# A change to a kernel

A Trainium2 kernel in Tile. Each change is traced through the code before it is run; then its result is given, and at the end why.

## The inputs

The reference program's inputs, by name, type and shape:

~~~text
x: float32 [2, 1024, 256]
ctx_1024: float32 [2, 77, 256]
mask_BxS2_bf1: bool [2, 77]
mask_Bx1x1xS2_ik0: int32 [2, 1, 1, 77]
L0_attn_Wq: float32 [256, 256]
L0_attn_Wk: float32 [256, 256]
L0_attn_Wv: float32 [256, 256]
L0_attn_Wo: float32 [256, 256]
L0_attn_W_down_kv: float32 [256, 64]
L0_attn_W_up_k: float32 [64, 256]
L0_attn_W_up_v: float32 [64, 256]
L0_xattn_Wq: float32 [256, 256]
L0_xattn_bq: float32 [256]
L0_xattn_Wk: float32 [256, 256]
L0_xattn_bk: float32 [256]
L0_xattn_Wv: float32 [256, 256]
L0_xattn_bv: float32 [256]
L0_xattn_Wo: float32 [256, 256]
L0_xattn_bo: float32 [256]
L0_ffn_w1: float32 [1024, 256]
L0_ffn_b1: float32 [1024]
L0_ffn_w2: float32 [256, 1024]
L0_ffn_b2: float32 [256]
L1_attn_Wq: float32 [256, 256]
L1_attn_bq: float32 [256]
L1_attn_Wk: float32 [256, 256]
L1_attn_bk: float32 [256]
L1_attn_Wv: float32 [256, 256]
L1_attn_bv: float32 [256]
L1_attn_Wo: float32 [256, 256]
L1_attn_bo: float32 [256]
L1_attn_random_matrix: float32 [16, 64]
L1_xattn_Wq: float32 [256, 256]
L1_xattn_bq: float32 [256]
L1_xattn_Wk: float32 [256, 256]
L1_xattn_bk: float32 [256]
L1_xattn_Wv: float32 [256, 256]
L1_xattn_bv: float32 [256]
L1_xattn_Wo: float32 [256, 256]
L1_xattn_bo: float32 [256]
L1_ffn_Wg: float32 [256, 8]
L1_ffn_bg: float32 [8]
L1_ffn_W1: float32 [8, 256, 1024]
L1_ffn_b1: float32 [8, 1024]
L1_ffn_W2: float32 [8, 1024, 256]
L1_ffn_b2: float32 [8, 256]
~~~

## The kernel

This version passes the check below. Parts that the changes do not touch are left out, as marked.

~~~python
import math
from contextlib import ExitStack, nullcontext
import concourse.bass as bass
import concourse.tile as tile
from concourse import mybir
from concourse.masks import make_identity
from concourse._compat import with_exitstack
F32 = mybir.dt.float32
F32R = mybir.dt.float32r
BF16 = mybir.dt.bfloat16
U8 = mybir.dt.uint8
I32 = mybir.dt.int32
# ... lines 13 to 15 left out
PSUM = bass.MemoryType.PSUM
P = 128
B, S, D = 2, 1024, 256
H, HD = 16, 16
SK = 77
SKE = 78
FF = 1024
NE = 8
NM = 64
KC = D // P
TPB = S // P
NT = B * TPB
BLK = 512
TPN = BLK // P
NBLK = S // BLK
NBIG = (2 * S * B + NE * (P - 1)) // (2 * P)
NSLOT = NBIG + NE
NCS = 2 * NBIG + NE
NFC = FF // P
BIGS, SMALLS = 17, 4
NG = 4
GP = 4
# ... lines 38 to 45 stand in the diff
FP = 1
NHID = 1
NQT = 4
NH = 6
# ... lines 50 to 70 left out
def decoder_kernel(ctx: ExitStack, tc: tile.TileContext, a: dict, out: bass.AP):
    nc = tc.nc
    const = ctx.enter_context(tc.tile_pool(name="const", bufs=1))
    xpool = ctx.enter_context(tc.tile_pool(name="x", bufs=1))
    dram = ctx.enter_context(tc.tile_pool(name="dram", bufs=1, space=bass.MemoryType.DRAM))
# ... lines 76 to 94 left out
    ones = const.tile([P, P], F32, tag="ones", name="ones")
    nc.gpsimd.memset(ones, 1.0)
# ... lines 97 to 102 left out
    def stacks_pool():
        sta_ctx = ExitStack()
        sta = sta_ctx.enter_context(tc.tile_pool(name="sta", bufs=1, side="right"))
        return sta_ctx, [
            sta.tile([P, 2, NBLK, 2, BLK], F32R, tag=f"kst{r}", name=f"kst{r}")
            for r in range(KR)
        ]
    sta_ctx, kst = stacks_pool()
    with ExitStack() as ph:
        wp = ph.enter_context(tc.tile_pool(name="a0w", bufs=1))
        tw = ph.enter_context(tc.tile_pool(name="a0t", bufs=2))
        qps = {
            r: ph.enter_context(tc.tile_pool(name=f"a0q{r}", bufs=1)) for r in (1, 2, 0)
# ... lines 116 to 121 left out
        ps_e = ph.enter_context(tc.tile_pool(name="a0e", bufs=2, space=PSUM))
# ... lines 123 to 140 left out
        RQ, RK = 3 * HD + 1, 3 * HD
        qst = {}
        one = ptp.tile([P, 1024], F32, tag="pT", name="one")[:, :BLK]
        nc.gpsimd.memset(one[:1], 1.0)
        for r in (1, 2, 0):
            qst[r] = qps[r].tile([P, 2, 2, 2, BLK], F32R, tag=f"qst{r}", name=f"qst{r}")
        for t in (kst[0], qst[0], qst[1], kst[1], qst[2]):
            nc.gpsimd.memset(t.bitcast(F32), 0.0)
        for t in kst:
            for s in range(2):
                nc.sync.dma_start(
# ... lines 152 to 154 left out
                    in_=one[:1].unsqueeze(1).to_broadcast([1, 4 * NBLK, BLK]),
                )
        qd, kd, vas = [], [], []
        for b in range(B):
            qd.append(dram.tile([H, RQ, NBLK, 2, BLK], F32, tag=f"qd{b}", name=f"qd{b}"))
            kd.append(dram.tile([H, RK, NBLK, 2, BLK], F32, tag=f"kd{b}", name=f"kd{b}"))
# ... lines 161 to 178 left out
        def prep_jobs(b, mvr, how):
# ... lines 180 to 182 left out
            def norm(i):
                if i % TPN == 0:
                    xTs[i // TPN] = tw.tile([P, KC, BLK], F32, tag="xT", name="xT")
                xT = xTs[i // TPN]
# ... lines 187 to 252 left out
        def load_k(b, g, n=None):
            t = kst[(b * NG + g) % KR]
            src = kd[b][4 * g : 4 * g + 4].rearrange("(a s) r n v t -> s r a n v t", s=2)
# ... lines 256 to 260 left out
        units = [(b, g, n) for b in range(B) for g in range(NG) for n in range(NBLK)]
        def load_q(u):
            b, g, n = units[u]
            t = qst[u % QR]
            src = qd[b][4 * g : 4 * g + 4, :, n].rearrange("(a s) r v t -> s r a v t", s=2)
# ... lines 266 to 308 left out
        def exp_job(u, step, j):
            b, g, n = units[u]
            p, s = divmod(j, 2)
            ps = ps_e.tile([P, 2, 512], F32, tag="e", name="e")
# ... lines 313 to 351 left out
        def pv_job(u, step, i):
# ... lines 353 to 356 left out
            if step < 2:
                kt = (1 - n) * TPN + 2 * step + i
                src, dst = slice(i * 512, (i + 1) * 512), slice(0, 512)
            else:
# ... lines 361 to 363 left out
                src, dst = ((slice(0, cut), slice(0, cut)),
# ... lines 365 to 472 left out
        def maxima(k):
            for _ in range(k):
# ... lines 475 to 477 left out
        def add_maxima(u):
            if u < len(units):
                todo.extend(lambda m=m: max_job(u, *m) for m in MAXES)
                todo.append(lambda: max_end(u))
# ... lines 482 to 487 left out
        while late:
# ... lines 489 to 492 left out
        for u in range(len(units) + 1):
            if u < len(units):
                b, g, n = units[u]
                if u + 2 < len(units):
                    load_q(u + 2)
                if n == 0 and u + 2 < len(units):
                    load_k(*units[u + 2][:2])
                add_maxima(u + 2)
                if u == 0:
                    how.update(psum=psum_later, queue=nc.gpsimd, sub=nc.vector)
                    late += [
                        lambda n=n, w=w, qk=qk: qk(w, 1, n) for n in range(NBLK) for w in (1, 0)
                    ]
                    norm, lat, qk, vals = prep_jobs(1, st1, how)
                    for k in range(NBLK):
                        late += [lambda i=i: norm(i) for i in range(k * TPN, (k + 1) * TPN)]
                        late.append(lambda k=k: lat(k))
# ... lines 510 to 513 left out
                for step in range(STEPS):
# ... lines 515 to 526 left out
                    if step == 1 and u:
# ... lines 528 to 532 left out
                        if u == len(units) - 1:
# ... lines 534 to 540 left out
            else:
                while pend:
                    pend.pop(0)()
                while late:
                    late.pop(0)()
                norm_job(u - 1)
                for i in range(TPN, TPB):
                    proj_job(B - 1, i, psum_last)
        am = small.tile([P, 2, B * KC, 1], F32, tag="am", name="am")
# ... lines 550 to 552 left out
        for c in range(B * KC):
# ... lines 554 to 558 left out
        nc.vector.tensor_reduce(top, pm[:1, : 8 * B * KC], AX.X, ALU.max)
# ... lines 560 to 562 left out
    def layers(sta_ctx, kst, general):
# ... lines 564 to 566 left out
        wk_ctx = ctx.enter_context(ExitStack())
# ... lines 568 to 575 left out
        hots_all = const2.tile([P, B * NBLK, 2, TPN, NE], BF16, tag="hots", name="hots")
# ... lines 577 to 579 left out
        got = {}
        def run(job):
            for _ in job:
                pass
        def staged(units, *stages):
# ... lines 585 to 591 stand in the diff
            at = [0.0] * len(parts)
            live = list(range(len(parts)))
            while live:
                for i in sorted(live, key=lambda i: at[i]):
# ... lines 596 to 600 left out
                    if cost is not None:
                        at[i] += cost
# ... lines 603 to 606 left out
        def rsqrt(v, k):
            y = small2.tile([P, k], F32, tag="rs_y", name="rs_y")
            got["rsqrt"] = nc.gpsimd.tensor_tensor(y, v, minus_half[:, :k], ALU.pow)
            return y
        def layernorm(tiles, put, after=None):
            k = len(tiles)
            mv = small2.tile([P, k, 2], F32, tag="mv", name="mv")
            for i, t in enumerate(tiles):
# ... lines 615 to 631 left out
            if after:
                stages.append((lambda i: after(tiles[i]), 0.5))
            yield from staged(range(k), *stages)
        def general_attention():
            with ExitStack() as ph:
# ... lines 637 to 646 left out
                def layernorm_T(b, pool, tag):
                    blocks = [pool.tile([P, KC, BLK], F32, tag=tag, name=tag) for _ in range(NBLK)]
                    def put(t, xn):
# ... lines 650 to 654 left out
                        nc.any.tensor_copy(
                            blocks[n][:, :, j * P : (j + 1) * P],
                            pt[:, : KC * P].rearrange("p (c t) -> p c t", c=KC),
                        )
                    run(layernorm(range(b * TPB, (b + 1) * TPB), put))
                    return blocks
# ... lines 661 to 672 left out
                def softmax_out(t, pv, w):
                    pv3 = pv[:, : H * HA].rearrange("p (h e) -> p h e", e=HA)
                    rden = small2.tile([P, H, 1], F32, tag="rden", name="rden")
                    nc.vector.reciprocal(rden, pv3[:, :, HD:HA])
                    o = wp.tile([P, H, HD], F32, tag="o", name="o", bufs=2)
                    nc.vector.tensor_tensor(o, pv3[:, :, :HD], rden.to_broadcast([P, H, HD]), ALU.mult)
                    project_out(t, o.rearrange("p h e -> p (h e)"), w)
                for b in range(B):
# ... lines 681 to 696 left out
                qp = ph.enter_context(tc.tile_pool(name="a0q", bufs=2))
# ... lines 698 to 703 left out
                def a0_scores(qz, kT, i, h):
                    g, j = divmod(h, GP)
                    ps = big()
# ... lines 707 to 756 left out
                for k in range(2):
                    qz = kvp.tile([P, NG, GP, QT * P], F32, tag=f"qz{k}", name=f"qz{k}")
                    nc.gpsimd.memset(qz, 0.0)
                    qzs.append(qz)
                def a0_queries(xT, k):
                    n, j = divmod(k * QT, TPN)
                    for g in range(NG):
                        pm = mm()
                        for c in range(KC):
                            nc.tensor.matmul(
                                pm[:, : QT * P],
                                lhsT=wq[:, c, g * P : (g + 1) * P],
                                rhs=xT[n][:, c, j * P : (j + QT) * P],
# ... lines 770 to 777 left out
                for b in range(B):
                    xT = layernorm_T(b, qp, "xT")
                    kT = kvp.tile([P, NG, S], F32, tag="kT", name="kT")
                    va = kvp.tile([P, TPB, H, HA], F32, tag="va", name="va")
                    nc.gpsimd.memset(va[:, :, :, HD:HA], 1.0)
                    for n in range(NBLK):
                        kvT = kvp.tile([P, KC, BLK], F32, tag="kvT", name="kvT")
                        for m in range(KC):
                            pm = mm()
                            for w_i, w in enumerate((wk, wv)):
                                for c in range(KC):
                                    nc.tensor.matmul(
                                        pm,
                                        lhsT=w[:, c, m * P : (m + 1) * P],
                                        rhs=xT[n][:, c, :],
# ... lines 793 to 796 left out
                        latT = qp.tile([NM, BLK], F32, tag="latT", name="latT")
# ... lines 798 to 804 left out
                        for g in range(NG):
# ... lines 806 to 809 left out
                            nc.any.tensor_copy(kT[:, g, n * BLK : (n + 1) * BLK], pm)
# ... lines 811 to 820 left out
                    a0_queries(xT, 0)
                    ahead = []
                    units = [(i, h) for i in range(TPB) for h in range(H)]
                    LOOK = 2
                    pv = None
                    for u in range(len(units) + LOOK):
                        if u < len(units):
                            i, h = units[u]
                            k = i // QT
                            if h == 0 and i % QT == 0 and (k + 1) * QT < TPB:
                                a0_queries(xT, k + 1)
                            ahead.append(a0_scores(qzs[k % 2], kT, i, h))
                        if u >= LOOK:
                            i, h = units[u - LOOK]
# ... lines 835 to 839 left out
                            if h == H - 1:
                                pending.append((b * TPB + i, pv))
                    flush()
        if general:
            with tc.tile_pool(name="act2", bufs=2) as act2:
# ... lines 845 to 850 stand in the diff
        ctxT = load_w(const3, "ctxT", B * SK)
        mask0 = const3.tile([P, B * SK], U8, tag="mask0", name="mask0")
        nc.sync.dma_start(out=mask0, in_=a["mask0"].to_broadcast([P, B * SK]))
        mask1 = const3.tile([P, B * SK], I32, tag="mask1", name="mask1")
        nc.sync.dma_start(out=mask1, in_=a["mask1"].to_broadcast([P, B * SK]))
        nc.sync.dma_start(out=rows, in_=a["rows"].to_broadcast([P, NROW]))
        ps_ones = [
            wk_ctx.enter_context(tc.tile_pool(name=f"ps_one{k}", bufs=k, space=PSUM))
            for k in (2, 3)
        ]
        ps_acc = wk_ctx.enter_context(tc.tile_pool(name="ps_acc", bufs=2, space=PSUM))
        ps_sum = wk_ctx.enter_context(tc.tile_pool(name="ps_sum", bufs=1, space=PSUM))
        wk_p = wk_ctx.enter_context(tc.tile_pool(name="wk", bufs=2))
        wts = wk_ctx.enter_context(tc.tile_pool(name="wts", bufs=1))
        fw_ctx = wk_ctx.enter_context(ExitStack())
        fw = fw_ctx.enter_context(tc.tile_pool(name="ffw", bufs=2))
        def layernorm_T(b, n, r_bias):
            yield from take("xT")
            xT = wk_0.tile([P, KC, BLK], F32, tag="xT", name="xT")
            t0 = b * TPB + n * TPN
            def put(t, xn):
# ... lines 872 to 874 left out
                nc.scalar.copy(
                    xT[:, :, (t - t0) * P : (t - t0 + 1) * P],
# ... lines 877 to 879 left out
            yield from layernorm(range(t0, t0 + TPN), put)
            return xT
# ... lines 882 to 884 left out
        def one(dt=F32, width=512):
            k = one_turn[0]
            one_turn[0] += 1
            pool = ps_ones[k >= EARLY_ONES and k % 5 >= 2]
            return pool.tile([P, width], dt, tag="one", name="one")
        def acc():
            return ps_acc.tile([P, 512], F32, tag="acc", name="acc")
# ... lines 892 to 912 stand in the diff
                for b in range(B)
            ]
        def split_out(dst, m, y):
            yh = wk_0.tile([P, BLK], F32R, tag="y", name="yh", bufs=NY)
            nc.scalar.copy(yh, y.bitcast(F32))
            nc.gpsimd.tensor_tensor(y, y.bitcast(F32), yh.bitcast(F32), ALU.subtract)
            for r, v in enumerate((yh, yh, y)):
# ... lines 920 to 931 stand in the diff
            return free[kind].pop(0)
        def head_rows(w, m, xT, bias_col, scale, dst):
            pm = one()
            for c in range(KC):
                nc.tensor.matmul(
                    pm, lhsT=w[:, c, m * P : (m + 1) * P], rhs=xT[:, c, :],
# ... lines 938 to 942 left out
        def values_out(pm, va, k, r_bv):
            nc.vector.tensor_tensor(
                va[:k, : H * HA].rearrange("p (h e) -> p h e", e=HA)[:, :, :HD],
# ... lines 946 to 949 left out
        def evacuate(pv):
            oT = wk_p.tile([P, BLK], F32, tag="oT", name="oT")
            nc.scalar.copy(oT, pv)
            return oT
        def finish(oT, o, g, floor):
            pm = one()
            for qt in range(TPN):
                nc.tensor.transpose(
                    pm[:, qt * P : (qt + 1) * P], oT[:, qt * P : (qt + 1) * P], ident
# ... lines 959 to 966 left out
            nc.vector.tensor_tensor(
                o[:, :, 64 * g : 64 * g + 64].rearrange("p q (j d) -> p q j d", d=HD),
                pm4[:, :, :, :HD],
                rden.to_broadcast([P, TPN, 4, HD]),
                ALU.mult,
            )
        def project(b, n, o, w):
# ... lines 974 to 992 left out
            yield from staged(range(TPN), (turn, 0.3), (multiply, 0.9))
        xq = scratch("xq", HR + 2)
        def xattn_prep(l, mask_raw):
            c_bk, c_neg, r_bv = ((C_BK0, C_NEG0, R_BV0), (C_BK1, C_NEG1, R_BV1))[l]
            NP, K2 = H // 2, B * SK
            def some(dt, name):
                if l:
                    return wk_p.tile([P, BLK], dt, tag="pT", name=name, bufs=NPT)
# ... lines 1001 to 1006 stand in the diff
                    else wk_0.tile([P, NP * P], F32, tag="xT", name="wkd")
                )
                nc.sync.dma_start(out=w, in_=a[f"x{l}_wkd"][c * P : (c + 1) * P, :])
                wkd.append(w)
# ... lines 1011 to 1021 left out
            for b in range(B):
                ks = wk_0.tile([P, H, P], F32R, tag="ks", name="ks")
                nc.gpsimd.memset(ks.bitcast(F32), 0.0)
                nc.vector.tensor_copy(
                    ks[:, :, SK:], cols[:, C_PAD : C_PAD + 1].unsqueeze(2).to_broadcast([P, H, P - SK])
                )
                kss.append(ks)
            for lo in range(0, NP, 3):
# ... lines 1030 to 1043 left out
                nc.vector.tensor_tensor(
                    y, pm[:, :width].rearrange("p (a k) -> p a k", k=K2),
                    cols[:, c_bk + lo : c_bk + hi].unsqueeze(2).to_broadcast(sh), ALU.add,
                )
                nc.gpsimd.tensor_tensor(y, y, mk[:, 0:1, :].to_broadcast(sh), ALU.mult)
                nc.gpsimd.tensor_tensor(y, y, mk[:, 1:2, :].to_broadcast(sh), ALU.add)
                yh = part(F32R, "kyh")
                nc.scalar.mul(yh, y, cols[:, C_SEL : C_SEL + 1])
                for b in range(B):
                    for s in range(2):
                        r, bs = slice(64 * s, 64 * s + 64), slice(b * SK, (b + 1) * SK)
                        nc.vector.tensor_tensor(
# ... lines 1056 to 1061 stand in the diff
                for c in range(KC):
                    nc.tensor.matmul(
                        pm[:SK, :D], lhsT=ctxT[:, c, b * SK : (b + 1) * SK], rhs=wv[:, c, :],
                        start=(c == 0), stop=(c == KC - 1),
                    )
                va = wk_0.tile([P, VW], F32, tag="va", name="va", bufs=4)
# ... lines 1068 to 1075 stand in the diff
            sta_ctx.close()
            pool = w2_ctx.enter_context(tc.tile_pool(name="w2a", bufs=1, side="right"))
            raw_w2(pool, 0)
            got["rt"] = rt_ctx.enter_context(tc.tile_pool(name="rt", bufs=1, side="right"))
            route_constants()
        def raw_w2(pool, k):
            hi, lo = (
                pool.tile([P, NE * W2], F32R, tag=f"w2{nm}{k}", name=f"w2{nm}{k}") for nm in "hl"
            )
            w2.append((hi, lo))
# ... lines 1086 to 1094 left out
        def split_w2(k, at, engine):
            hi, lo = (t[:, at : at + 512] for t in w2[k])
            nc.scalar.copy(hi, lo.bitcast(F32))
            engine.tensor_tensor(lo, lo.bitcast(F32), hi.bitcast(F32), ALU.subtract)
        def xattn(l, b, n, ws, kv):
            wq, wo = ws
            ks, va = kv
            c_bq = (C_BQ0, C_BQ1)[l]
            r_bo = (R_BO0, R_BO1)[l]
            def queries():
                xT = yield from layernorm_T(b, n, r_bo)
                for m in range(KC):
                    y = wk_0.tile([P, BLK], F32R, tag="y", name="yl", bufs=NY)
                    head_rows(wq, m, xT, c_bq, 0.25, y.bitcast(F32))
                    split_out(xq[b][n], m, y)
                    yield 1.8
                free["xT"].append(None)
            def maxima(q):
                mx = wk_p.tile([P, TPN, H, 1], F32, tag="xmx", name="xmx")
                for qt in range(TPN):
                    for lo, hi in ((0, 3), (3, 6), (6, 8)):
                        ps = one()
# ... lines 1117 to 1123 stand in the diff
                            )
                        nc.vector.tensor_reduce(
                            mx[:, qt, 2 * lo : 2 * hi, :],
                            ps[:, : 2 * (hi - lo) * SKE].rearrange("p (h k) -> p h k", k=SKE),
# ... lines 1128 to 1132 left out
                for qt in range(TPN):
                    nc.tensor.transpose(pm[:H, qt * P : (qt + 1) * P], mx[:, qt, :, 0], ident)
                mh, ml = (
                    wk_0.tile([P, BLK], F32R, tag="y", name=nm, bufs=NY)[:H] for nm in ("mh", "ml")
                )
                mf = ml.bitcast(F32)
                nc.vector.tensor_scalar(mf, pm[:H, :], -1.0, None, ALU.mult)
                nc.vector.tensor_copy(mh, mf)
                nc.vector.tensor_tensor(ml, mf, mh.bitcast(F32), ALU.subtract)
# ... lines 1142 to 1148 stand in the diff
                pts, pvs = {}, {}
                def weigh(g):
# ... lines 1151 to 1157 stand in the diff
                        pts[h] = pt
                def sum_up(g):
                    pv = acc()
                    for j in range(4):
# ... lines 1162 to 1167 left out
                yield from staged(
# ... lines 1169 to 1172 left out
            yield from queries()
            yield from take("heads")
            q = yield from take("stack")
            if any(q is t for t in blank):
                blank[:] = [t for t in blank if t is not q]
                fill_ones(q)
            stack_in(q, xq[b][n])
            yield W_STACK
# ... lines 1181 to 1186 stand in the diff
                    load_w2()
            yield from project(b, n, o, wo)
            free["heads"].append(None)
        def ffn_weights():
            wq_, means = [], []
            for name, rows_n, width in (("f_w1", D, FF), ("f_w2", FF, D)):
                C = rows_n // P
# ... lines 1194 to 1199 stand in the diff
                        in_=a[name][i * hc * P : (i + 1) * hc * P].rearrange("(c p) n -> p c n", p=P),
                    )
                    s = small2.tile([P, 1], F32, tag="asum", name="asum")
                    nc.vector.tensor_reduce(s, w, AX.X, ALU.add, apply_absolute_value=True)
                    parts.append(w)
                    sums.append(s)
                    yield 2.2
                pm = one()
                for i in range(2):
                    nc.tensor.matmul(
                        pm[:, :1], lhsT=ones, rhs=sums[i], start=(i == 0), stop=(i == 1)
                    )
                mean = fw.tile([P, 1], F32, tag=f"mean_{name}", name=f"mean_{name}", bufs=1)
                nc.vector.tensor_scalar(mean, pm[:, :1], 1.0 / (D * FF), 1e-5, ALU.mult, ALU.max)
                means.append(mean)
                rmean = small2.tile([P, 1], F32, tag="rmean", name="rmean")
                nc.vector.reciprocal(rmean, mean)
                wt = fw.tile([P, C, width], BF16, tag=f"q_{name}", name=f"q_{name}", bufs=1)
                for i in range(2):
                    w = parts[i]
                    nc.vector.tensor_scalar(w, w, rmean, MAGIC, ALU.mult, ALU.add)
                    nc.vector.tensor_scalar(w, w, MAGIC, 1.0, ALU.subtract, ALU.min)
                    nc.vector.tensor_scalar(
# ... lines 1223 to 1228 stand in the diff
        def ffn(tiles, wq_, means):
            w1q, w2q = wq_
            K = len(tiles)
            def rms(ssq, width):
# ... lines 1233 to 1235 left out
            def stats(src, width, ssq, amax, i):
                sq = fw.tile([P, FF], BF16, tag="sq", name="sq", bufs=1)
                nc.scalar.activation(
                    sq[:, :width], src, AF.Square, accum_out=ssq[:, i : i + 1]
                )
                nc.vector.tensor_reduce(
                    amax[:, i : i + 1], src, AX.X, ALU.max, apply_absolute_value=True
# ... lines 1243 to 1250 left out
            def units(amax, r, k):
# ... lines 1252 to 1254 left out
                nc.gpsimd.tensor_tensor(unit, unit, means[k].to_broadcast([P, K]), ALU.mult)
                return unit
            def quantized_T(src, sc, width, k):
                C = width // P
                nc.vector.tensor_scalar(src, src, sc, MAGIC, ALU.mult, ALU.add)
                q = fw.tile([P, width], BF16, tag=f"q{k}", name=f"q{k}")
                nc.vector.tensor_scalar(q, src, MAGIC, None, ALU.subtract)
# ... lines 1262 to 1264 left out
                qT = fw.tile([P, C, P], BF16, tag=f"q{k}T", name=f"q{k}T", bufs=(NQT, 2)[k])
# ... lines 1266 to 1270 left out
            def put(t, xn):
                stats(xn, D, ssq, amax, len(xns))
                xns.append(xn)
                add_row(t, R_FB2)
            yield from layernorm(tiles, put)
            sc1 = scales(amax)
            unit1 = units(amax, rms(ssq, D), 0)
            yield 1.0
            hs, qTs = {}, {}
            ssq2 = small2.tile([P, K], F32, tag="ssq2", name="ssq2")
            amax2 = small2.tile([P, K], F32, tag="amax2", name="amax2")
# ... lines 1282 to 1287 stand in the diff
                    ps = one()
                    for c in range(KC):
                        nc.tensor.matmul(
                            ps, lhsT=qT[:, c, :], rhs=w1q[:, c, c2 * 512 : (c2 + 1) * 512],
                            start=(c == 0), stop=(c == KC - 1),
                        )
                    nc.vector.scalar_tensor_tensor(
                        h[:, c2 * 512 : (c2 + 1) * 512], ps, unit1[:, i : i + 1],
                        rows[:, R_FB1 + c2 * 512 : R_FB1 + (c2 + 1) * 512], ALU.mult, ALU.add,
                    )
            yield from staged(range(K), (first, 0.6))
            yield from take("hidden")
            yield from staged(range(K), (up, 1.4))
# ... lines 1301 to 1303 left out
                stats(hs[i], FF, ssq2, amax2, i)
                yield 1.2
            sc2 = scales(amax2)
            unit2 = units(amax2, rms(ssq2, FF), 1)
# ... lines 1308 to 1313 stand in the diff
                for c in range(NFC):
                    nc.tensor.matmul(
                        pm[:, :D], lhsT=qT[:, c, :], rhs=w2q[:, c, :],
                        start=(c == 0), stop=(c == NFC - 1),
                    )
                t = tiles[i]
                nc.vector.scalar_tensor_tensor(
                    xs[t], pm[:, :D], unit2[:, i : i + 1], xs[t], ALU.mult, ALU.add
# ... lines 1322 to 1327 stand in the diff
            e = wk_p.tile([P, BLK], F32, tag="pT", name="fe", bufs=NPT)
            feature_turn[0] ^= 1
            if feature_turn[0]:
                nc.scalar.activation(e, ps, AF.Relu, scale=-1.0)
                nc.scalar.activation(e, e, AF.Exp, scale=-1.0)
            else:
                nc.vector.tensor_scalar(e, ps, 0.0, None, ALU.min)
                nc.scalar.activation(e, e, AF.Exp)
            nc.vector.scalar_tensor_tensor(dst, ps, 0.0, e, ALU.max, ALU.add)
        sums_of, kv_of, started = {}, {}, set()
        def weigh_values(kvp):
            kvT = wk_p.tile([P, BLK], F32, tag="pT", name="kvT", bufs=NPT).rearrange(
# ... lines 1340 to 1353 left out
            nc.scalar.copy(kv.rearrange("p g m -> p (g m)"), pm)
            return kv
        def linear_attention(b, n, ws):
            wq, wk, wv, wo = ws
# ... lines 1358 to 1363 stand in the diff
            for w, c_b, dst in ((wk, C_ABK, kT), (wq, C_ABQ, (qT[:, 0, :], qT[:, 1, :]))):
                for m in range(KC):
                    head_rows(w, m, xT, c_b, 1.0, dst[m])
                    yield 1.8
            while n and (b, n - 1) not in sums_of:
                yield None
            if not n:
                yield from take("sums")
# ... lines 1372 to 1374 left out
            def keys(u):
                j, half = u
                if not half:
                    pm = one()
                    for c in range(KC):
                        nc.tensor.matmul(
                            pm[:, :D], lhsT=xT[:, c, j * P : (j + 1) * P], rhs=wv[:, c, :],
# ... lines 1382 to 1386 left out
                ps = one()
                nc.tensor.matmul(
                    ps, lhsT=kT[half][:, j * P : (j + 1) * P], rhs=rm, start=True, stop=True
                )
                kfs[u] = wk_p.tile([P, BLK], F32, tag="pT", name="kfe", bufs=NPT)
                features(kfs[u], ps)
            def sums(u):
# ... lines 1394 to 1412 left out
            yield from staged(
                [(j, half) for j in range(TPN) for half in range(2)], (keys, 1.4), (sums, 0.5)
            )
            free["xT"].append(None)
            sums_of[b, n] = True
            if n == NBLK - 1:
                kv_of[b] = weigh_values(kvp)
                free["sums"].append(None)
            while b not in kv_of:
                yield None
            kv = kv_of[b]
            yield from take("heads")
            o = wk_p.tile([P, TPN, D], F32, tag="o", name="o")
            qfs, pvs = {}, {}
            def queries(g):
                for k in range(2):
                    ps = one()
                    nc.tensor.matmul(
                        ps, lhsT=rm[:, (2 * g + k) % 4 * P : ((2 * g + k) % 4 + 1) * P],
                        rhs=qT[:, g // 2, :], start=True, stop=True,
                    )
                    qfs[g, k] = wk_p.tile([P, BLK], F32, tag="pT", name="qfe", bufs=NPT)
                    features(qfs[g, k], ps)
# ... lines 1436 to 1441 left out
                    )
                pvs[g] = evacuate(pv)
            yield from staged(
# ... lines 1445 to 1455 stand in the diff
            SH = [P, TPN, NE]
            g = small2.tile(SH, F32, tag="g", name="g")
            t0 = b * TPB + n * TPN
            hots = hots_all[:, b * NBLK + n]
# ... lines 1460 to 1467 left out
            def score(t):
                xT = xTs.pop(t)
                pm = one()
                for c in range(KC):
                    nc.tensor.matmul(
                        pm[:, :NE], lhsT=xT[:, c, :], rhs=wg[:, c, :],
# ... lines 1474 to 1478 left out
            yield from layernorm(range(t0, t0 + TPN), put, score)
            if len(ends) == B * NBLK - 1:
# ... lines 1481 to 1485 left out
            nc.vector.tensor_tensor(g, g, top.to_broadcast(SH), ALU.subtract)
# ... lines 1487 to 1489 left out
            for k in range(2):
# ... lines 1491 to 1493 left out
                nc.vector.tensor_tensor(rank, g, best.to_broadcast(SH), ALU.is_equal)
                nc.vector.scalar_tensor_tensor(
                    rank, rank, -float(NE), eidx.to_broadcast(SH), ALU.mult, ALU.add
# ... lines 1497 to 1499 left out
                nc.vector.tensor_tensor(h, rank, first.to_broadcast(SH), ALU.is_equal)
# ... lines 1501 to 1507 left out
            nc.vector.tensor_tensor(
                share, share, total.unsqueeze(1).to_broadcast([P, 2, TPN, 1]), ALU.mult
# ... lines 1510 to 1514 left out
            nc.vector.tensor_tensor(
                share, share, tot.unsqueeze(1).to_broadcast([P, 2, TPN, 1]), ALU.mult,
            )
            hw = small2.tile([P, 2, TPN, NE], F32, tag="hw", name="hw", bufs=1)
            nc.gpsimd.tensor_tensor(
                hw, hots, share.to_broadcast([P, 2, TPN, NE]), ALU.mult
# ... lines 1521 to 1524 left out
            got["gw"] = nc.gpsimd.dma_start(
# ... lines 1526 to 1529 left out
        def route_constants():
            rt = got["rt"]
            pidx = got["pidx"] = rt.tile([P, 1, P], F32, tag="pidx", name="pidx")
            nc.gpsimd.iota(pidx.bitcast(I32), pattern=[[0, 1], [1, P]], base=0, channel_multiplier=0)
            nc.vector.tensor_copy(pidx, pidx.bitcast(I32))
            p1 = got["p1"] = rt.tile([P, 1], F32, tag="p1", name="p1")
            nc.gpsimd.iota(p1.bitcast(I32), pattern=[[0, 1]], base=1, channel_multiplier=1)
            nc.vector.tensor_copy(p1, p1.bitcast(I32))
            tidx = got["tidx"] = rt.tile([P, NT, 1], BF16, tag="tidx", name="tidx")
            nc.vector.tensor_copy(tidx, pidx[:, 0, :NT].unsqueeze(2))
            tri = got["tri"] = rt.tile([P, P], BF16, tag="tri", name="tri")
            nc.vector.tensor_copy(tri, ones)
# ... lines 1542 to 1545 left out
            ones_h = got["ones_h"] = rt.tile([P, P], BF16, tag="ones_h", name="ones_h")
            nc.vector.tensor_copy(ones_h, ones)
            got["place"] = rt.tile([P, B * NBLK, TPN, NE], F32, tag="place", name="place")
        def floor_p(dst, src, off, scale):
            nc.vector.tensor_scalar(dst, src, off, scale, ALU.add, ALU.mult)
            nc.vector.tensor_scalar(dst, dst, MAGIC, None, ALU.add)
            nc.vector.tensor_scalar(dst, dst, MAGIC, None, ALU.subtract)
        def ranks(b, n):
            rt = got["rt"]
            hots, both = hots_all[:, b * NBLK + n], both_of[b, n]
            SHB, SHC, SHR = [P, TPN, NE], [P, 2, TPN, NE], [P, 2 * TPN, P]
            pm = one()[:, : TPN * NE]
            nc.tensor.matmul(
                pm, lhsT=got["tri"], rhs=both.rearrange("p t e -> p (t e)"), start=True, stop=False
            )
            for d in range(1, TPN):
                nc.tensor.matmul(
                    pm[:, d * NE :], lhsT=got["ones_h"],
# ... lines 1564 to 1567 left out
            if places:
                nc.tensor.matmul(
                    rank, lhsT=got["ones_h"], rhs=got["upto"].unsqueeze(1).to_broadcast(SHB),
# ... lines 1571 to 1573 left out
            with nc.allow_low_precision("whole numbers up to NT"):
                nc.vector.tensor_reduce(upto, both.rearrange("p t e -> p e t"), AX.X, ALU.add)
            if places:
                nc.vector.tensor_tensor(upto, upto, got["upto"], ALU.add)
            got["upto"] = upto
            c = got["place"][:, b * NBLK + n]
            floor_p(c, rank, 0.5 - 0.5 * P, 1.0 / P)
            row = rt.tile(SHB, F32, tag="row", name="row")
            nc.vector.scalar_tensor_tensor(row, c, -float(P), rank, ALU.mult, ALU.add)
            hr = rt.tile(SHC, BF16, tag="hr", name="hr")
            nc.vector.tensor_tensor(hr, hots, row.unsqueeze(1).to_broadcast(SHC), ALU.mult)
# ... lines 1585 to 1587 left out
            places.append(hot_r)
            def hot():
                nc.vector.tensor_tensor(
                    hot_r, got["pidx"].to_broadcast(SHR), q_row.to_broadcast(SHR), ALU.is_equal
                )
            if len(places) < B * NBLK:
                hot()
            else:
                got["hot"] = hot
        def add_biases(b, n, psum, pool, tag, bufs):
# ... lines 1598 to 1601 left out
            gT = pool.tile([P, BLK], F32, tag=tag, name="gT", bufs=bufs)[:NE]
# ... lines 1603 to 1613 left out
        def chain(b, n):
            ws, kvs = got["x0"]
            yield from xattn(0, b, n, ws, kvs[b])
            while "f" not in got:
                yield None
            t0 = b * TPB + n * TPN
            yield from beside(
                *(ffn(range(t, t + TPN // FP), *got["f"]) for t in range(t0, t0 + TPN, TPN // FP))
            )
            if "a1" not in got:
# ... lines 1624 to 1631 stand in the diff
            ends.append((b, n))
            k = len(ends)
            if k <= EARLY:
                yield from add_biases(b, n, one, wk_0, "y", NY)
                while "rt" not in got or len(places) < k - 1:
                    yield None
                ranks(b, n)
# ... lines 1639 to 1645 stand in the diff
                    nc.sync.dma_start(
                        out=xq[b][n, 8 * k : 8 * k + 8, HR:, :].rearrange(
                            "h r (k t) -> h (r k) t", t=32
                        ),
                        in_=zeros[:8].unsqueeze(1).to_broadcast([8, 2 * BLK // 32, 32]),
# ... lines 1651 to 1658 stand in the diff
                try:
                    with tc.high_priority(HP) if j < 2 and done[j] < UNTIL else nullcontext():
                        cost = next(jobs[j])
                except StopIteration:
                    jobs[j] = None
                    break
                if cost is not None:
                    done[j] += cost
                    for w in waits:
                        done[w] = max(done[w], done[j])
                    break
                waits.append(j)
        wk_ctx.close()
        ps_big = ctx.enter_context(tc.tile_pool(name="ps_big", bufs=NPU, space=PSUM))
        ps_one = ctx.enter_context(tc.tile_pool(name="ps_one", bufs=8 - NPU, space=PSUM))
        def one():
            return ps_one.tile([P, 512], F32, tag="one", name="one")
        mp = ctx.enter_context(tc.tile_pool(name="mp", bufs=1))
        w1p = ctx.enter_context(tc.tile_pool(name="w1p", bufs=2))
# ... lines 1678 to 1680 left out
        rt = rt2_ctx.enter_context(tc.tile_pool(name="rt2", bufs=1))
        pidx, place = got["pidx"], got["place"]
        pm = one()
        nc.tensor.matmul(pm[:, :NE], lhsT=got["ones_h"], rhs=got["upto"], start=True, stop=True)
        sums = [mp.tile([P, 2, 2 * NE], F32, tag=f"sum{k}", name=f"sum{k}") for k in range(2)]
        for t in sums:
            nc.vector.memset(t, 0.0)
        src, dst = sums
        large = src[:, 0, NE:]
        floor_p(large, pm[:, :NE], -0.5, 0.5 / P)
        nc.vector.scalar_tensor_tensor(
            src[:, 1, NE:], large, -2.0 * P, pm[:, :NE], ALU.mult, ALU.add
        )
        nc.vector.tensor_scalar(src[:, 1, NE:], src[:, 1, NE:], 0.0, None, ALU.is_gt)
        bound = rt.tile([P, 1, NE], F32, tag="bound", name="bound", bufs=1)
        nc.vector.tensor_scalar(bound, large.unsqueeze(1), 2.0, None, ALU.mult)
        k = 1
        while k < NE:
            nc.vector.tensor_tensor(
                dst[:, :, NE:], src[:, :, NE:], src[:, :, NE - k : 2 * NE - k], ALU.add
            )
            src, dst, k = dst, src, 2 * k
        base, upto = src[:, :, NE - 1 : 2 * NE - 1], src[:, :, NE:]
        past = rt.tile([1, NSLOT, NE], F32, tag="past", name="past", bufs=1)
        for j, (lo, m) in enumerate(((0, NBIG), (NBIG, NE))):
            nc.vector.tensor_tensor(
                past[:, lo : lo + m],
                upto[:1, j : j + 1].to_broadcast([1, m, NE]),
                pidx[:1, :, :m].rearrange("p o s -> p s o").to_broadcast([1, m, NE]),
# ... lines 1710 to 1720 left out
        nc.vector.tensor_tensor(small, place, bound.to_broadcast(SH), ALU.is_ge)
        nc.vector.scalar_tensor_tensor(
            col, base[:, 0:1].to_broadcast(SH), 2.0, place, ALU.mult, ALU.add
        )
        nc.vector.scalar_tensor_tensor(
            gap, base[:, 1:2].to_broadcast(SH), 2.0 * NBIG, col, ALU.add, ALU.subtract
# ... lines 1727 to 1729 left out
        SHC = [P, B * NBLK, 2, TPN * NE]
        hc = rt.tile(SHC, F32, tag="hc", name="hc")
        nc.vector.tensor_tensor(
            hc, hots_all.rearrange("p b c t e -> p b c (t e)"),
            col.rearrange("p (b o t) e -> p b o (t e)", o=1, t=TPN).to_broadcast(SHC), ALU.mult,
# ... lines 1735 to 1739 left out
        got["hot"]()
# ... lines 1741 to 1743 left out
        for k, (b, n) in enumerate(ends):
            at = (b * NBLK + n) * N2
            hot_s = rt.tile(SHS, BF16, tag="hot_s", name="hot_s", bufs=2)
            nc.vector.tensor_tensor(
                hot_s, pidx[:, :, :NCS].to_broadcast(SHS),
                q_col[:, at : at + N2, :].to_broadcast(SHS), ALU.is_equal,
            )
            hot_t = rt.tile([P, N2, 2, NCS], BF16, tag="hot_t", name="hot_t", bufs=2)
            nc.vector.tensor_scalar(hot_t[:, :, 0, :], hot_s, got["p1"], None, ALU.mult)
            for c in range(2):
                cs = slice(c * TPN, (c + 1) * TPN)
                t0 = b * TPB + n * TPN
                nc.vector.tensor_tensor(
                    hot_t[:, cs, 1, :], hot_s[:, cs, :],
                    got["tidx"][:, t0 : t0 + TPN, :].to_broadcast([P, TPN, NCS]), ALU.mult,
# ... lines 1759 to 1792 left out
        done = [xs_wide[b * TPB + n * TPN + i] for b, n in ends[:-1] for i in range(TPN)]
# ... lines 1794 to 1804 left out
        def fetch(s):
            e = expert(nc.sync, s)
            ws = []
            for k in range(4):
                c, f = k % KC, k // KC * 512
                ws.append(w1p.tile([P, 512], F32, tag="w1", name="w1", bufs=NW1))
# ... lines 1811 to 1825 left out
        def slot_turn(s):
# ... lines 1827 to 1834 left out
            if s >= NBIG:
                xT = spare("y")[:, :D].rearrange("p (c t) -> p c t", c=KC)
# ... lines 1837 to 1891 left out
        def slot_down(s, parts, xgs):
# ... lines 1893 to 1896 left out
            for j, (hh, hl) in enumerate(parts):
                for i, pm in enumerate(pms):
                    for f in range(j * count, (j + 1) * count):
                        at = (f - j * count) * width + i * P
# ... lines 1901 to 1950 left out
    with tc.If(flag > 0):
        sta_ctx, kst = stacks_pool()
# ... lines 1953 to 2050 left out
~~~

## The check

Each version is built for the chip and then run in the instruction-level simulator with its race detector on. The run must end, and the outputs must be finite and agree with the reference within bounds. A version can fail by a data race, a semaphore race, a deadlock, NaN or inf, wrong values, a read of memory that it has not written, or a refusal by the build. The simulator fills memory that was never written with NaN and refuses most reads of bytes that still belong to an earlier tile. Tile gives a tile its slot at its first write; tiles of one tag take their slots in the order in which the code first writes them, while other ready work may be reordered; a deadlock over slots is found when the kernel is built. The race detector takes semaphore waits and drains, with what follows from them, as order. Queue order serves between TensorE's matmuls and transposes, except in the row-tile case below; on another engine it does not order a compute instruction's write after an earlier compute instruction's read, whatever the distance. It also counts as data races, when nothing orders them, two engines on one PSUM bank and 32-partition quadrant, reads included; two matmuls from different row tiles of one tiling mode into one bank and quadrant; and two Pool instructions in which different Q7 cores both read or both write the same 16 partitions, the cores being counted from each operand's start partition. A wait on an engine's compute instruction covers its earlier compute instructions. Most reads of SBUF or PSUM bytes last written under another tensor's name are refused, padding included.

## Change 1, to the kernel above

~~~diff
--- before.py
+++ after.py
@@ -38,8 +38,10 @@
 HA = HD + 1
 VW = H * HA + 15
 LAG = 10.0
+X1_AT = 0.0
 HP0, HP, UNTIL = 300, 300, 15.0
-EARLY_ONES = 17
+FW_AT = 10.0
+EARLY_ONES = 11
 NPT = 8
 W_STACK, W_MAX, W_LN = 10.0, 8.0, 3.0
 NY = 5
@@ -585,7 +587,9 @@
             for k in range(len(units) + len(stages) - 1):
                 for j, (stage, cost) in enumerate(stages):
                     if 0 <= k - j < len(units):
-                        stage(units[k - j])
+                        waits = stage(units[k - j])
+                        if waits:
+                            yield from waits
                         if cost:
                             yield cost
         def beside(*parts):
@@ -845,6 +849,7 @@
                 general_attention()
         const3 = wk_ctx.enter_context(tc.tile_pool(name="const3", bufs=1))
         wk_0 = wk_ctx.enter_context(tc.tile_pool(name="wk0", bufs=2))
+        wts_0 = wk_ctx.enter_context(tc.tile_pool(name="wts0", bufs=1))
         act2 = wk_ctx.enter_context(tc.tile_pool(name="act2", bufs=2))
         const4 = wk_ctx.enter_context(tc.tile_pool(name="const4", bufs=1))
         rows = const4.tile([P, NROW], F32, tag="rows", name="rows")
@@ -892,21 +897,37 @@
         def weights(names, l):
             ws = []
             for n in names:
-                w = wts.tile([P, KC, D], F32, tag=f"{l[0]}{n}", name=f"{l}{n}")
+                pool = wts_0 if l[0] == "x" else wts
+                w = pool.tile([P, KC, D], F32, tag=f"{l[0]}{n}", name=f"{l}{n}")
                 nc.sync.dma_start(out=w, in_=a[f"{l}_w{n}"].rearrange("(c p) n -> p c n", p=P))
                 ws.append(w)
             return ws
         HR = 3 * HD
-        stk = [t.rearrange("p a n v t -> p (a n v) t") for t in kst]
+        stk = [[t.rearrange("p a n v t -> p (a n v) t")] for t in kst]
         blank = list(stk)
-        def fill_ones(t):
-            for k in range(2):
-                nc.sync.dma_start(
-                    out=t[64 * k + HR + 2 : 64 * k + HR + 4].bitcast(F32).rearrange(
-                        "p a (k t) -> p (a k) t", t=P
-                    ),
-                    in_=ones[:2].unsqueeze(1).to_broadcast([2, 8 * BLK // P, P]),
-                )
+        def pair(q, p):
+            k = H // 2 // len(q)
+            return q[p // k][:, p % k, :]
+        def fill_ones(q):
+            for t in q:
+                for k in range(2):
+                    nc.sync.dma_start(
+                        out=t[64 * k + HR + 2 : 64 * k + HR + 4].bitcast(F32).rearrange(
+                            "p a (k t) -> p (a k) t", t=P
+                        ),
+                        in_=ones[:2].unsqueeze(1).to_broadcast([2, t.shape[1] * BLK // P, P]),
+                    )
+        def third_stack():
+            while "x1" not in got or got.get("ffns", 0) < B * NBLK:
+                yield None
+            q = []
+            for _ in range(4):
+                yield from take("h")
+                t = fw.tile([P, 2, BLK], F32R, tag="h", name="q3", bufs=NH)
+                nc.gpsimd.memset(t.bitcast(F32), 0.0)
+                q.append(t)
+            blank.append(q)
+            free["stack"].append(q)
         def scratch(name, rows_n):
             return [
                 dram.tile([NBLK, H, rows_n, BLK], F32, tag=f"{name}{b}", name=f"{name}{b}")
@@ -920,12 +941,18 @@
                 nc.sync.dma_start(
                     out=dst[8 * m : 8 * m + 8, r * HD : (r + 1) * HD, :], in_=v.bitcast(F32)
                 )
-        def stack_in(t, src):
+        def stack_in(q, src):
             v = src.rearrange("(a s) r t -> s r a t", s=2)
             k = src.shape[1]
-            for s in range(2):
-                nc.sync.dma_start(out=t[64 * s : 64 * s + k].bitcast(F32), in_=v[s])
-        free = {"stack": list(stk), "hidden": [None] * NHID, "sums": [None], "xT": [None] * 2, "heads": [None] * 3}
+            at = 0
+            for t in q:
+                to = at + t.shape[1]
+                for s in range(2):
+                    nc.sync.dma_start(
+                        out=t[64 * s : 64 * s + k].bitcast(F32), in_=v[s][:, at:to]
+                    )
+                at = to
+        free = {"stack": list(stk), "hidden": [None] * NHID, "h": [None] * NH, "sums": [None], "xT": [None] * 2, "heads": [None] * 3}
         def take(kind):
             while not free[kind]:
                 yield None
@@ -1001,6 +1028,8 @@
                 return wk_0.tile([P, BLK], dt, tag="y", name=name, bufs=NY)
             wkd = []
             for c in range(KC):
+                if l:
+                    yield from take("h")
                 w = (
                     fw.tile([P, NP * P], F32, tag="h", name="wkd", bufs=NH)
                     if l
@@ -1056,6 +1085,9 @@
                             kss[b][r, 2 * lo + s : 2 * hi : 2, :SK], y[r, :, bs],
                             yh[r, :, bs].bitcast(F32), ALU.subtract,
                         )
+                yield 2.5
+            if l:
+                free["h"] += [None] * KC
             kvs = []
             for b in range(B):
                 pm = one()
@@ -1068,8 +1100,9 @@
                 nc.gpsimd.memset(va, 1.0)
                 values_out(pm, va, SK, r_bv)
                 kvs.append((kss[b], va))
+                yield 0.8
             return kvs
-        ended, w2 = [], []
+        ended, w2, weighed = [], [], [0, 0]
         W2 = NFC // 2 * D
         def load_w2():
             fw_ctx.close()
@@ -1117,7 +1150,7 @@
                         for p in range(lo, hi):
                             nc.tensor.matmul(
                                 ps[:, 2 * (p - lo) * SKE : 2 * (p - lo + 1) * SKE],
-                                lhsT=q[:, p, qt * P : (qt + 1) * P],
+                                lhsT=pair(q, p)[:, qt * P : (qt + 1) * P],
                                 rhs=ks[:, 2 * p : 2 * p + 2, :SKE],
                                 start=True,
                                 stop=True,
@@ -1142,7 +1175,11 @@
                 for k, v in enumerate((mh, ml)):
                     for s in range(2):
                         r = 64 * s + HR + k
-                        nc.sync.dma_start(out=q[r : r + 1].bitcast(F32), in_=v[s::2].bitcast(F32))
+                        k, row = H // 2 // len(q), v[s::2].bitcast(F32)
+                        for i, t in enumerate(q):
+                            nc.sync.dma_start(
+                                out=t[r : r + 1].bitcast(F32), in_=row[i * k : (i + 1) * k]
+                            )
                 yield W_MAX
             def values(q):
                 o = wk_p.tile([P, TPN, D], F32, tag="o", name="o")
@@ -1151,7 +1188,7 @@
                     for h in range(4 * g, 4 * g + 4):
                         ps = one()
                         nc.tensor.matmul(
-                            ps, lhsT=ks[:, h, :], rhs=q[:, h // 2, :], start=True, stop=True
+                            ps, lhsT=ks[:, h, :], rhs=pair(q, h // 2), start=True, stop=True
                         )
                         pt = wk_p.tile([P, BLK], F32, tag="pT", name="pT", bufs=NPT)
                         nc.scalar.activation(pt, ps, AF.Exp)
@@ -1181,6 +1218,7 @@
             yield from maxima(q)
             o = yield from values(q)
             free["stack"].append(q)
+            weighed[l] += 1
             if l:
                 ended.append((b, n))
                 if len(ended) == B * NBLK:
@@ -1194,6 +1232,7 @@
                 hc = C // 2
                 parts, sums = [], []
                 for i in range(2):
+                    yield from take("h")
                     w = fw.tile([P, hc * width], F32, tag="h", name=f"{name}_{i}", bufs=NH)
                     nc.sync.dma_start(
                         out=w.rearrange("p (c n) -> p c n", c=hc),
@@ -1223,6 +1262,7 @@
                         wt[:, i * hc : (i + 1) * hc, :].rearrange("p c n -> p (c n)"),
                         w, -1.0, None, ALU.max,
                     )
+                    free["h"].append(None)
                     yield 2.0
                 wq_.append(wt)
             got["f"] = wq_, means
@@ -1282,6 +1322,7 @@
             def first(i):
                 qTs[i] = quantized_T(xns[i], sc1[:, i : i + 1], D, 0)
             def up(i):
+                yield from take("h")
                 qT = qTs.pop(i)
                 h = hs[i] = fw.tile([P, FF], F32, tag="h", name="h", bufs=NH)
                 for c2 in range(2):
@@ -1308,6 +1349,7 @@
             yield 1.0
             def second(i):
                 qTs[i] = quantized_T(hs.pop(i), sc2[:, i : i + 1], FF, 1)
+                free["h"].append(None)
             def down(i):
                 qT = qTs.pop(i)
                 pm = one()
@@ -1322,6 +1364,7 @@
                 )
             yield from staged(range(K), (second, 1.2), (down, 1.0))
             free["hidden"].append(None)
+            got["ffns"] = got.get("ffns", 0) + 1
         rm = wts.tile([P, 8 * NM], F32, tag="rm", name="rm")
         feature_turn = [0]
         def features(dst, ps):
@@ -1358,6 +1401,7 @@
             while n and (b, n - 1) not in started:
                 yield None
             xT = yield from layernorm_T(b, n, R_ABO)
+            yield from take("h")
             started.add((b, n))
             kT = [wk_0.tile([P, BLK], F32, tag="y", name="kT", bufs=NY) for _ in range(KC)]
             qT = fw.tile([P, KC, BLK], F32, tag="h", name="qT", bufs=NH)
@@ -1445,11 +1489,12 @@
                 range(NG), (queries, 2.4), (outputs, 0.9),
                 (lambda g: finish(pvs.pop(g), o, g, 256.0e-6), 0.5),
             )
+            free["h"].append(None)
             yield from project(b, n, o, wo)
             free["heads"].append(None)
         def xattn_weights(l, mask):
-            kvs = xattn_prep(l, mask)
-            return weights("qo", f"x{l}"), kvs
+            kvs = yield from xattn_prep(l, mask)
+            got[f"x{l}"] = weights("qo", f"x{l}"), kvs
         gws = {}
         def gates(b, n):
             xTs = {}
@@ -1624,8 +1669,8 @@
                 nc.sync.dma_start(out=rm, in_=a["a1_rm"])
                 got["a1"] = weights("qkvo", "a1")
             yield from linear_attention(b, n, got["a1"])
-            if "x1" not in got:
-                got["x1"] = xattn_weights(1, mask1)
+            while "x1" not in got:
+                yield None
             ws, kvs = got["x1"]
             yield from xattn(1, b, n, ws, kvs[b])
             yield from gates(b, n)
@@ -1639,7 +1684,7 @@
             elif k == B * NBLK:
                 ranks(b, n)
         with tc.high_priority(HP0):
-            got["x0"] = xattn_weights(0, mask0)
+            run(xattn_weights(0, mask0))
         for b in range(B):
             for n in range(NBLK):
                 for k in range(2):
@@ -1651,8 +1696,14 @@
                     )
         ends = []
         EARLY = 2
-        jobs = [chain(b, n) for b in range(B) for n in range(NBLK)] + [ffn_weights()]
-        done = [LAG * j for j in range(len(jobs) - 1)] + [LAG]
+        def second_keys():
+            while weighed[0] < B * NBLK:
+                yield None
+            yield X1_AT
+            yield from xattn_weights(1, mask1)
+        blocks = [(b, n) for b in range(B) for n in range(NBLK)]
+        jobs = [chain(b, n) for b, n in blocks] + [ffn_weights(), second_keys(), third_stack()]
+        done = [LAG * j for j in range(len(blocks))] + [FW_AT, 0.0, 0.0]
         while any(jobs):
             waits = []
             for j in sorted((j for j in range(len(jobs)) if jobs[j]), key=lambda j: done[j]):
~~~

### Trace

1. Hunks in order.
 - Constants: `X1_AT`, `FW_AT`, and `EARLY_ONES` 17 to 11, which moves the turn between the two `ps_ones` pools.
 - `staged`: a stage's return value is now `yield from`ed when truthy.
 - Pool `wts_0`: the `xq` and `xo` weights move there from `wts`.
 - `stk` becomes a list of lists; `pair` is new, and `fill_ones` and `stack_in` are rewritten for one or several tiles; `third_stack` adds four `[P, 2, BLK]` tiles of tag `h`.
 - `free["h"]` holds NH = 6 tokens, taken and returned in `xattn_prep`, `ffn_weights`, `up`/`second` and `linear_attention`, and only taken in `third_stack`.
 - `maxima`: `lhsT=pair(q, p)`, and the DMAs of `mh`/`ml` into stack rows are rewritten. `weigh`: `rhs=pair(q, h // 2)`.
 - `weighed`, `got["ffns"]`, and `xattn_weights` as a generator run by `second_keys`; the job list gains two jobs, `second_keys` and `third_stack`.

2. `staged`. `up` contains `yield from take("h")`, so the call returns a generator, which is truthy and gets run. `first`, `second` and `down` return None. Some stage lambdas in `layernorm` and `xattn` are left out, so whether one returns an instruction cannot be told. In the printed ones, `score`'s tail is left out and `finish` shows no return in its visible part. Nothing printed fails here.

3. Size of tag `h`. `h` is FF * 4 = 4096 bytes, `wkd` is 8 * 128 * 4 = 4096, a weight half is 1024 * 4 = 4096, `qT` is 2 * 512 * 4 = 4096 and `q3` is 2 * 512 * 4 = 4096. The slot size does not grow. `wts_0` takes two 2 KiB tags that `wts` loses, so the total stays.

4. Do the tokens bound the live tiles? `ffn_weights` takes one per half and appends after the last `tensor_scalar` on `w`. `second` appends after `quantized_T(hs.pop(i), ...)`. `xattn_prep` takes KC = 2 and returns 2 after the `lo` loop. `linear_attention` takes one before `qT` and returns it after its `staged`. Each return follows the last access in the text, so at most six are live.

5. Can the job loop stop with everyone waiting for `h`? `third_stack` starts only once all four FFNs have ended and `x1` exists, so after that only `qT` users compete. The bad case is four tokens in `third_stack`, one in (0,0), one in (1,0) and none for (0,1), because (0,0) waits for `kv_of[0]`. The one `hidden` token serialises the FFNs, and the block lags are 0, 10, 20 and 30. So (0,1) ends its FFN well before (1,1) ends the fourth, and it then needs only one layernorm before its take. Once batch 0 is done, 4 + 2 = 6 tokens suffice for batch 1. The stall is possible on paper but unlikely with these lags.

6. Second weights. `weighed[l] += 1` stands before `project(b, n, o, wo)`, so could `x1`'s `xo` be written while `x0`'s `wo` is still to be read? Tag `xo` has one slot, and the new DMA waits for the old tile's release, which depends on all its accessors. `project` does not depend on the new weight, so there is no cycle. The `ks` tiles (two slots) of layer 1 come after all four `values` of layer 0. This closes.

7. Shapes of `stack_in`, `fill_ones` and `pair`. For a `kst` stack, `q` has length 1, `t.shape[1]` is 8, `k` in `pair` is 8, and pair 5 is `q[0][:, 5, :]`. For the third stack, `k` is 2 and pair 5 is `q[2][:, 1, :]`. `stack_in` slices `v[s][:, 0:2]`, `2:4`, `4:6` and `6:8`. The ones source is `t.shape[1] * BLK // P` = 32 or 8 blocks of 128, which matches `(a k)`. `third_stack` zeroes its tiles first, so rows 52 to 63 are written under that name. `fill_ones` sets rows 50, 51, 114 and 115; `stack_in` writes rows 0 to 49 and 64 to 113.

8. The row DMAs in `maxima`. The lines are `for k, v in enumerate((mh, ml)):`, `for s in range(2):`, `r = 64 * s + HR + k`, then `k, row = H // 2 // len(q), v[s::2].bitcast(F32)`. Is `k` still the enumerate value when `s` is 1? It is not: the assignment in the `s` = 0 trip overwrites it. With a `kst` stack:
 - `mh`, s = 0: k = 0, r = 48, then k = 8.
 - `mh`, s = 1: r = 64 + 48 + 8 = 120, where 112 was written before.
 - `ml`, s = 0: k = 1, r = 49, then k = 8.
 - `ml`, s = 1: r = 120 again, where 113 was written before.

 Rows 112 and 113 keep the zeros that came through `stack_in` from the `zeros` fill of `xq`. Row 120 holds `ml` and is not refreshed by `stack_in`. All rows are in bounds, and Tile orders the two writes.

9. Effect with a `kst` stack. `weigh` computes `lhsT=ks[:, h, :]` against `pair(q, h // 2)` and then `AF.Exp`. For odd `h` the negated maximum no longer enters through rows 112 and 113, so the exponentials are unshifted. A softmax ratio survives that if nothing overflows and no row underflows as a whole, but any weight on row 120 would shift it. The contents of `a["x0_wkd"]` at that row are left out.

10. Effect with the third stack. There `H // 2 // len(q)` = 8 // 4 = 2. For s = 1, r = 64 + 48 + 2 = 114 for both `mh` and `ml`. Row 114 is one of the two ones rows that `fill_ones` set for the odd heads, and `fill_ones` runs only once, while the stack is in `blank`. So a constant 1 is replaced by the small remainder `ml`. That row multiplies row 114 of `ks`, a constant term of the scores. The C_NEG and C_PAD columns suggest that such terms carry the mask and the padding, though the column contents are left out. Odd heads then lose part of that term as well as their maximum.

11. Is the third stack used? It is appended after `x1` exists and the FFNs end. Layer 1 takes stacks four times from a FIFO of three, so at least one block is likely to get it. Every earlier block already suffers step 9.

12. Remaining places. `run(xattn_weights(0, mask0))` drives the generator and sets `got["x0"]`; with `l` = 0 it takes no `h`. `yield X1_AT` gives 0.0, which is not None, and is handled as a cost. `fw_ctx.close()` comes after the last `ended` append, when no `q3` access remains. `t.shape[1]` and `row[i * k : (i + 1) * k]` stay in range: 0:8, or 0:2 to 6:8.

13. Weighing. Certain on every schedule is the overwritten `k` in `maxima`: odd heads put `mh` and `ml` in row 120 or 114 in place of 112 and 113. All bytes involved are written and ordered, so neither a race nor an unwritten read follows. Finite but wrong attention output is the foremost forecast. Overflow of the unshifted `Exp` is the second possibility, and a stall over `h` is remote. A pass would need small scores and a third stack whose lost constant does not matter.

Verdict before the run: it gives wrong values (chance of passing: 7 in 100).

### Result

The version produced NaN or inf.

~~~text
NonfiniteError: dt.float32@one_6716_set:[[512, 128], [1, 512]]_acted has 9652 nonfinite elements, 14.727783203125%
~~~

## Trying a fix

Step 8 names the fault, step 13 its overflow. The 9652 nonfinite elements are 14.73% of the [512, 128] set of `one_6716_set`; `_acted` likely marks `weigh`'s `Exp` of unshifted odd-head scores. A repair must keep the inner tile count from overwriting the enumerate's `k`.

~~~diff
--- before.py
+++ after.py
@@ -1176,8 +1176,8 @@
                     for s in range(2):
                         r = 64 * s + HR + k
-                        k, row = H // 2 // len(q), v[s::2].bitcast(F32)
+                        per, row = H // 2 // len(q), v[s::2].bitcast(F32)
                         for i, t in enumerate(q):
                             nc.sync.dma_start(
-                                out=t[r : r + 1].bitcast(F32), in_=row[i * k : (i + 1) * k]
+                                out=t[r : r + 1].bitcast(F32), in_=row[i * per : (i + 1) * per]
                             )
                 yield W_MAX
~~~

With `per` separate, `r` is 48 and 112 for `mh`, 49 and 113 for `ml`, so both parities get their negated maxima and row 114 keeps its ones. No tile, count or byte is added. The abort may have hidden a later fault in `third_stack`, whose split tiles and shared `h` slots come into use only late. The token stall of step 5 remains a small risk. A pass is likely. Chance of passing: 85 in 100.

The patched version passed the check.

The pass confirms the rebinding as the fault. The patch cures it: `r` again takes 48, 112, 49 and 113. It gives up nothing of the change and adds no order; the patched version was not run on a chip. That `third_stack`'s tiles were used is not shown. The cause's "the [512, 128] set" misreads a step and count pair: the set is 128 rows of 512 elements.

## Why change 1 failed

A Python assignment to an outer loop's variable inside an inner loop holds until the outer loop next advances, so here the row computed from it moves from the second inner trip on. Before the change one DMA per row wrote all pairs, no count was needed and `k` stayed whole. The unshifted `Exp` overflows fp32 above about 88. The wrong rows are fixed in the built program, so a chip would be harmed too.

The trace in hindsight. Step 8 had the right rows, and step 9 said that odd heads' exponentials are unshifted. The error came in step 13. Step 9's "A softmax ratio survives that if nothing overflows" left its condition open, and step 13 put finite wrong values first and overflow second without a reason for that order.

The printed code leaned the other way. The kernel spends a whole pass on `maxima`, negates the result with `nc.vector.tensor_scalar(mf, pm[:H, :], -1.0, None, ALU.mult)` and splits it into `mh` and `ml`. Such a correction matters most where scores are large, and there `AF.Exp` can overflow without it. Score sizes are not printed, so this was a lean rather than a proof.

Step 10's arithmetic for row 114 of the third stack is right, and the same patch removes that damage. The token scheme of step 5 is unchanged in the patched version, which ran to the end without a stall.

To carry over. When an edit adds an assignment inside a loop, check that it does not rebind a loop variable that is read again before its own loop advances. If the lost write is a softmax's subtracted maximum, overflow in the Exp is possible, and the size of the scores decides whether it comes.
